# DLRM tower: embedding lookups, pairwise dot products and three-layer top network

A Trainium2 kernel in raw Bass, and a series of changes to it. Each change is traced through the code, then its result is given.

The kernel handles 128-row tiles in pairs. The sync engine loads indices, dense rows, weights and the small tables, and GPSIMD gathers the rows of the features in `GROUPS` other than 0, the dense one. The tensor engine transposes the dense and gathered rows into the two banks of `ps_t`, looks up the `LOOKUP` features with one-hot matmuls, forms the pairwise products in `ps_g` and runs the three layers in `ps_m`. The vector engine empties bank 0 of `ps_t` and builds the one-hot matrices, while the scalar engine empties bank 1 and applies the activations. Every hand-over is an explicit semaphore, and `place` gives each use of `ps_t` after the prologue its bank and the count of evacuations that must come first.

## The inputs

The reference program's inputs, by name, type and shape:

~~~text
r_dense_features: float32 [2048, 128]
ids: int32 [2048, 26]
tbl_0: float32 [1250, 128]
tbl_1: float32 [125000, 128]
tbl_2: float32 [1250, 128]
tbl_3: float32 [1000, 128]
tbl_4: float32 [1250, 128]
tbl_5: float32 [1000, 128]
tbl_6: float32 [1250, 128]
tbl_7: float32 [1250, 128]
tbl_8: float32 [1250, 128]
tbl_9: float32 [1250, 128]
tbl_10: float32 [1000, 128]
tbl_11: float32 [1250, 128]
tbl_12: float32 [1000, 128]
tbl_13: float32 [12500, 128]
tbl_14: float32 [1250, 128]
tbl_15: float32 [1000, 128]
tbl_16: float32 [1000, 128]
tbl_17: float32 [1250, 128]
tbl_18: float32 [1000, 128]
tbl_19: float32 [12500, 128]
tbl_20: float32 [12500, 128]
tbl_21: float32 [1250, 128]
tbl_22: float32 [1250, 128]
tbl_23: float32 [12500, 128]
tbl_24: float32 [12500, 128]
tbl_25: float32 [12500, 128]
W_top1: float32 [607, 512]
b_top1: float32 [512]
W_top2: float32 [512, 256]
b_top2: float32 [256]
W_top3: float32 [256, 1]
~~~

## The kernel

This version passes the check below.

~~~python
import concourse.bass as bass
from concourse import mybir
from contextlib import ExitStack
P = 128
QUAD = 32
def dlrm_tower_kernel(nc, dense, ids, tables, W1, b1, W2, b2, W3, y):
    fp32, fp32r, fp16, i32 = mybir.dt.float32, mybir.dt.float32r, mybir.dt.float16, mybir.dt.int32
    ALU = mybir.AluOpType
    ACT = mybir.ActivationFunctionType
    B, D = dense.shape
    F = len(tables)
    N = F + 1
    H1, H2 = W2.shape
    TILES = B // P
    PAIRS = TILES // 2
    PAIR_ROWS = N * (N - 1) // 2
    LANES = P // QUAD
    MQ = -(-(N - 1) // LANES)
    UNITS = 4
    UG = P // LANES // UNITS
    BANK = 512
    HC1, HC2 = H1 // P, H2 // P
    LOOKUP = (13, 16, 19, 4, 6, 11, 17)
    GROUPS = ((0, 1, 2, 3), (7, 8, 9, 10), (20, 21, 22, 23), (24, 25, 26, 5), (12, 15, 18, 14))
    NG, GROUP, NL = len(GROUPS), len(GROUPS[0]), len(LOOKUP)
    assert sorted(LOOKUP + sum(GROUPS, ())) == list(range(N)) and GROUPS[0][0] == 0
    ROWS = tables[LOOKUP[0] - 1].shape[0]
    assert all(tables[n - 1].shape[0] == ROWS for n in LOOKUP)
    LC = -(-ROWS // P)
    LP = ROWS // LC
    assert LP * LC == ROWS
    JOBS = [(0, 1), (2, 3), (4, 5), (6,)]
    JOB_OF = {x: g for g, job in enumerate(JOBS) for x in job}
    SLOT = {x: job.index(x) for job in JOBS for x in job}
    assert sorted(JOB_OF) == list(range(NL))
    NJ = len(JOBS)
    OHB = 4
    def runs(features):
        out, a = [], 0
        while a < len(features):
            e = a + 1
            step = features[e] - features[a] if e < len(features) else 1
            while e < len(features) and step > 0 and features[e] - features[e - 1] == step:
                e += 1
            out.append((a, features[a], features[e - 1] + 1, step if e > a + 1 else 1, e - a))
            a = e
        return out
    def columns(q):
        return min(MQ, N - 1 - MQ * q)
    def rows_of_chunk(mm):
        return QUAD * sum(mm < columns(q) for q in range(LANES))
    def pair_row(n, m):
        return D + n * (2 * N - n - 1) // 2 + (m - n - 1)
    pair_runs = []
    for n in range(N - 1):
        for q in range(LANES):
            lo = max(0, n - MQ * q)
            if lo < columns(q):
                pair_runs.append((n, lo, columns(q), q))
    def uses_of(jobs):
        first = [("T", 0, k) for k in range(NG)]
        second = [("T", 1, k) for k in range(NG)]
        if not jobs:
            return first + second
        return first + [("J", 0)] + second + [("J", g) for g in range(1, NJ)]
    PRO = [("J", g) for g in range(NJ)]
    STEADY = len(uses_of(True))
    assert len(PRO) % 2 == 0 and STEADY % 2 == 0
    ctx = ExitStack()
    with ctx:
        def sb(name, shape, dt=fp32):
            return ctx.enter_context(nc.sbuf_tensor(name, shape, dt))
        def pb(name, shape):
            return ctx.enter_context(nc.psum_tensor(name, shape, fp32))
        def sem(name):
            return ctx.enter_context(nc.semaphore(name))
        ident = sb("ident", [P, P])
        ident16 = sb("ident16", [P, P], fp16)
        w_dense = sb("w_dense", [D, H1])
        w_dense2 = sb("w_dense2", [D, H1])
        w_pair = sb("w_pair", [P, MQ, H1])
        w2_sb = sb("w2_sb", [P, HC1, H2])
        w3_sb = sb("w3_sb", [P, HC2])
        b1_sb = sb("b1_sb", [P, HC1])
        b2_sb = sb("b2_sb", [P, HC2])
        stage = sb("stage", [LP, 3, LC * D])
        tab_h = sb("tab_h", [LP, NL, LC, D])
        tab_l = sb("tab_l", [LP, NL, LC, D])
        row_i = sb("row_i", [LP, LC], i32)
        row = sb("row", [LP, LC])
        ids_all = sb("ids_all", [P, TILES, F], i32)
        ids16 = sb("ids16", [P, NL, TILES], fp16)
        onehot = sb("onehot", [LP, OHB, LC, 2 * P])
        stash = sb("stash", [D, NL, 2 * P])
        idx = sb("idx", [P, 2, F], i32)
        emb = sb("emb", [P, 2, NG, GROUP, D])
        featT = sb("featT", [D, 2, P, QUAD])
        denseT = sb("denseT", [D, 2, P])
        pairs = sb("pairs", [P, MQ, P])
        h1 = sb("h1", [P, HC1, P])
        h2 = sb("h2", [P, HC2, P])
        y_sb = sb("y_sb", [P, TILES])
        ps_t = pb("ps_t", [P, 2, BANK])
        ps_g = pb("ps_g", [P, 2, UG, P])
        ps_m = pb("ps_m", [P, BANK])
        ps_id = pb("ps_id", [P, 2, 2 * P])
        s_wd, s_wp, s_w2, s_ids = sem("s_wd"), sem("s_wp"), sem("s_w2"), sem("s_ids")
        s_stage = [sem(f"s_stage{x}") for x in range(3)]
        s_gather = [[sem(f"s_gather{b}_{k}") for k in range(NG)] for b in range(2)]
        s_idx = [sem(f"s_idx{b}") for b in range(2)]
        s_dense = [sem(f"s_dense{b}") for b in range(2)]
        s_open = sem("s_open")
        s_out = sem("s_out")
        s_zero, s_zero_feat, s_ident0, s_ident, s_ident16, s_row0, s_row, s_ids16, s_wsum = (
            sem(n) for n in ("s_zero", "s_zero_feat", "s_ident0", "s_ident", "s_ident16", "s_row0", "s_row",
                             "s_ids16", "s_wsum"))
        s_tab_h, s_tab_l = sem("s_tab_h"), sem("s_tab_l")
        s_tr, s_gram, s_p1, s_p2, s_py = (sem(n) for n in ("s_tr", "s_gram", "s_p1", "s_p2", "s_py"))
        s_id, s_looked = sem("s_id"), sem("s_looked")
        s_use_v, s_use_a, s_dt = sem("s_use_v"), sem("s_use_a"), sem("s_dt")
        s_onehot, s_placed = sem("s_onehot"), sem("s_placed")
        s_gram_v, s_gram_a = sem("s_gram_v"), sem("s_gram_a")
        s_h1, s_h2, s_y = sem("s_h1"), sem("s_h2"), sem("s_y")
        block = ctx.enter_context(nc.Block())
        dense_t = dense.rearrange("(p t) d -> t p d", t=TILES)
        ids_t = ids.rearrange("(p t) f -> t p f", t=TILES)
        def unit_move(u, j, q):
            c = columns(q)
            m0 = (N - 1) * j + MQ * q
            s0 = u * UG * LANES + j
            return (pairs[QUAD * q:QUAD * (q + 1), 0:c, s0:s0 + LANES * (UG - 1) + 1:LANES]
                    .rearrange("p m g -> p g m"),
                    ps_g[QUAD * j:QUAD * (j + 1), u % 2, :, m0:m0 + c])
        def group_moves(bank, b, k):
            return [(featT[:, b, :, f0:end:step].rearrange("p s f -> p f s"),
                     ps_t[:, bank, a * P:(a + n) * P].rearrange("p (f s) -> p f s", s=P))
                    for a, f0, end, step, n in runs(GROUPS[k])]
        def stash_moves(b):
            return [(featT[:, b, :, f0:end:step].rearrange("p s f -> p f s"),
                     stash[:, a:a + n, b * P:(b + 1) * P])
                    for a, f0, end, step, n in runs(LOOKUP)]
        def job_move(bank, g):
            n = len(JOBS[g])
            return (stash[:, JOBS[g][0]:JOBS[g][0] + n, :].rearrange("p x s -> p (x s)"),
                    ps_t[:, bank, 0:n * 2 * P])
        def all_pairs(eng, pair):
            pair(0, True, True)
            with eng.Fori(1, PAIRS - 1) as i:
                pair(i, False, True)
            pair(PAIRS - 1, False, False)
        def place(use, i, jobs):
            p = uses_of(jobs).index(use)
            return p % 2, len(PRO) // 2 + STEADY // 2 * i + p // 2
        def transposed(i, b, k):
            return (2 * i + b) * NG + k + 1
        def looked_up(g, r):
            return NL * r + JOBS[g][-1] + 1
        @block.sync
        def _(sp):
            def load_tile(i, b):
                sp.dma_start(idx[:, b, :], ids_t[2 * i + b]).then_inc(s_idx[b], 16)
                sp.dma_start(emb[:, b, 0, 0, :], dense_t[2 * i + b]).then_inc(s_dense[b], 16)
            def load_table(x):
                if x >= 3:
                    sp.wait_ge(s_tab_h, x - 2)
                    sp.wait_ge(s_tab_l, x - 2)
                sp.dma_start(stage[:, x % 3, :],
                             tables[LOOKUP[x] - 1].rearrange("(p c) d -> p (c d)", c=LC)).then_inc(s_stage[x % 3], 16)
            load_tile(0, 0)
            sp.dma_start(ids_all[:], ids.rearrange("(p t) f -> p t f", t=TILES)).then_inc(s_ids, 16)
            load_table(0)
            load_table(1)
            load_tile(0, 1)
            load_table(2)
            sp.dma_start(w_dense[:], W1[0:D, :]).then_inc(s_wd, 16)
            sp.dma_start(w_dense2[:], W1[D + PAIR_ROWS:D + PAIR_ROWS + D, :]).then_inc(s_wd, 16)
            for x in range(3, NL):
                load_table(x)
            sp.wait_ge(s_zero, 1)
            for n, lo, hi, q in pair_runs:
                r = pair_row(n, 1 + MQ * q + lo)
                part = QUAD * q + n
                sp.dma_start(w_pair[part:part + 1, lo:hi, :],
                             W1[r:r + hi - lo, :].rearrange("(a r) h -> a r h", a=1)).then_inc(s_wp, 16)
            sp.dma_start(w2_sb[:], W2.rearrange("(c p) n -> p c n", p=P)).then_inc(s_w2, 16)
            with nc.allow_non_contiguous_dma(reason="bias and last-layer vectors, 4 bytes a partition"):
                sp.dma_start(b1_sb[:], b1.rearrange("(c p) -> p c", p=P)).then_inc(s_w2, 16)
                sp.dma_start(b2_sb[:], b2.rearrange("(c p) -> p c", p=P)).then_inc(s_w2, 16)
                sp.dma_start(w3_sb[:], W3.rearrange("(c p) o -> p (c o)", p=P)).then_inc(s_w2, 16)
            def pair(i, jobs):
                for b in range(2):
                    sp.wait_ge(s_tr, transposed(i - 1, b, NG - 1))
                    load_tile(i, b)
            with sp.Fori(1, PAIRS) as i:
                pair(i, True)
            sp.wait_ge(s_y, TILES)
            sp.dma_start(y.rearrange("(p t) o -> p (t o)", t=TILES), y_sb[:]).then_inc(s_out, 16)
            sp.wait_ge(s_out, 16)
        @block.gpsimd
        def _(pool):
            pool.memset(ident[:], 0.0).then_inc(s_ident0, 1)
            pool.wait_ge(s_ident0, 1)
            pool.affine_select(out=ident[:], in_=ident[:], compare_op=ALU.not_equal, fill=1.0, base=0,
                               pattern=[[-1, P]], channel_multiplier=1).then_inc(s_ident, 1)
            pool.iota(row_i[:], pattern=[[1, LC]], base=0, channel_multiplier=LC).then_inc(s_row0, 1)
            pool.memset(w_pair[:], 0.0).then_inc(s_zero, 1)
            def tile(i, b):
                pool.wait_ge(s_idx[b], 16 * (i + 1))
                pool.sem_inc(s_open, 1)
                for k in range(NG):
                    for x, n in enumerate(GROUPS[k]):
                        if n:
                            pool.indirect_dma_start(
                                emb[:, b, k, x, :], None, tables[n - 1][:, :],
                                bass.IndirectOffsetOnAxis(ap=idx[:, b, n - 1:n], axis=0),
                            ).then_inc(s_gather[b][k], 16)
            for b in range(2):
                tile(0, b)
            with pool.Fori(1, PAIRS) as i:
                for b in range(2):
                    tile(i, b)
        @block.vector
        def _(dve):
            nc.vector.memset(featT[:, :, :, N:QUAD], 0.0).then_inc(s_zero_feat, 1)
            dve.wait_ge(s_row0, 1)
            nc.vector.tensor_copy(row[:], row_i[:]).then_inc(s_row, 1)
            dve.wait_ge(s_ident, 1)
            nc.vector.tensor_copy(ident16[:], ident[:]).then_inc(s_ident16, 1)
            dve.wait_ge(s_ids, 16)
            for x, n in enumerate(LOOKUP):
                nc.vector.tensor_copy(ids16[:, x, :], ids_all[:, :, n - 1]).then_inc(s_ids16, 1)
            dve.wait_ge(s_row, 1)
            def one_hots(x, r):
                dve.wait_ge(s_id, NJ * r + JOB_OF[x] + 1)
                before = NL * r + x - OHB + 1 if x >= OHB else NL * (r - 1) + (x + OHB if x + OHB < NL else x) + 1
                if x >= OHB or not (isinstance(r, int) and r == 0):
                    dve.wait_ge(s_looked, before)
                for c in range(LC):
                    last = nc.vector.tensor_scalar(onehot[:, x % OHB, c, :].bitcast(fp32r), ps_id[0:LP, SLOT[x], :],
                                                   row[:, c:c + 1], None, ALU.is_equal)
                last.then_inc(s_onehot, 1)
            def evacuate(use, i, jobs):
                bank, _ = place(use, i, jobs)
                if bank:
                    return
                if use[0] == "J":
                    dve.wait_ge(s_looked, looked_up(use[1], i + 1))
                    dve.wait_ge(s_placed, 2 * (i + 1))
                    nc.vector.tensor_copy(*job_move(0, use[1])).then_inc(s_use_v, 1)
                    return
                _, b, k = use
                dve.wait_ge(s_tr, transposed(i, b, k))
                if k == 0:
                    nc.vector.tensor_copy(denseT[:, b, :], ps_t[:, 0, 0:P]).then_inc(s_dt, 1)
                for move in group_moves(0, b, k):
                    last = nc.vector.tensor_copy(*move)
                last.then_inc(s_use_v, 1)
            def gram(i, b, units):
                t = 2 * i + b
                for u in units:
                    dve.wait_ge(s_gram, t * UNITS + u + 1)
                    for j in (0, 1):
                        for q in range(LANES):
                            last = nc.vector.tensor_copy(*unit_move(u, j, q))
                    last.then_inc(s_gram_v, 1)
            for g in range(NJ):
                for x in JOBS[g]:
                    one_hots(x, 0)
                for x in JOBS[g]:
                    dve.wait_ge(s_stage[x % 3], 16 * (x // 3 + 1))
                    dve.wait_ge(s_tab_h, x + 1)
                    nc.vector.tensor_tensor(tab_l[:, x].rearrange("p c d -> p (c d)").bitcast(fp32r), stage[:, x % 3, :],
                                            tab_h[:, x].rearrange("p c d -> p (c d)"), ALU.subtract).then_inc(s_tab_l, 1)
                if g % 2:
                    dve.wait_ge(s_looked, looked_up(g - 1, 0))
                    nc.vector.tensor_copy(*job_move(0, g - 1)).then_inc(s_use_v, 1)
            dve.wait_ge(s_wd, 32)
            nc.vector.tensor_tensor(w_dense[:], w_dense[:], w_dense2[:], ALU.add).then_inc(s_wsum, 1)
            def evacuate_tile(i, b, jobs, g):
                for k in range(NG):
                    evacuate(("T", b, k), i, jobs)
                    if jobs and k % 2 == 0 and k // 2 < len(JOBS[g]):
                        one_hots(JOBS[g][k // 2], i + 1)
            def pair(i, first, jobs):
                evacuate_tile(i, 0, jobs, 0)
                if jobs:
                    one_hots(JOBS[1][0], i + 1)
                    evacuate(("J", 0), i, jobs)
                    for x in JOBS[1][1:]:
                        one_hots(x, i + 1)
                gram(i, 0, range(UNITS))
                evacuate_tile(i, 1, jobs, 2)
                if jobs:
                    evacuate(("J", 1), i, jobs)
                    for x in JOBS[3]:
                        one_hots(x, i + 1)
                gram(i, 1, (0, 1))
                if jobs:
                    evacuate(("J", 2), i, jobs)
                gram(i, 1, (2, 3))
                if jobs:
                    evacuate(("J", 3), i, jobs)
            all_pairs(dve, pair)
        @block.scalar
        def _(act):
            for x in range(NL):
                act.wait_ge(s_stage[x % 3], 16 * (x // 3 + 1))
                nc.scalar.copy(tab_h[:, x].rearrange("p c d -> p (c d)").bitcast(fp32r),
                               stage[:, x % 3, :]).then_inc(s_tab_h, 1)
                if x == JOBS[2][-1]:
                    act.wait_ge(s_looked, looked_up(1, 0))
                    nc.scalar.copy(*job_move(1, 1)).then_inc(s_use_a, 1)
            act.wait_ge(s_looked, looked_up(3, 0))
            nc.scalar.copy(*job_move(1, 3)).then_inc(s_use_a, 1)
            act.wait_ge(s_w2, 64)
            def evacuate(use, i, jobs):
                bank, _ = place(use, i, jobs)
                if not bank:
                    return
                if use[0] == "J":
                    act.wait_ge(s_looked, looked_up(use[1], i + 1))
                    act.wait_ge(s_placed, 2 * (i + 1))
                    nc.scalar.copy(*job_move(1, use[1])).then_inc(s_use_a, 1)
                    return
                _, b, k = use
                act.wait_ge(s_tr, transposed(i, b, k))
                if k == 0:
                    nc.scalar.copy(denseT[:, b, :], ps_t[:, 1, 0:P]).then_inc(s_dt, 1)
                for move in group_moves(1, b, k):
                    last = nc.scalar.copy(*move)
                last.then_inc(s_use_a, 1)
            def gram(i, b, units):
                t = 2 * i + b
                for u in units:
                    act.wait_ge(s_gram, t * UNITS + u + 1)
                    for j in (2, 3):
                        for q in range(LANES):
                            last = nc.scalar.copy(*unit_move(u, j, q))
                    last.then_inc(s_gram_a, 1)
            def relu1(t):
                act.wait_ge(s_p1, t + 1)
                for c in range(HC1):
                    last = nc.scalar.activation(h1[:, c, :], ps_m[:, c * P:(c + 1) * P], ACT.Relu,
                                                bias=b1_sb[:, c:c + 1])
                last.then_inc(s_h1, 1)
            def relu2(t):
                act.wait_ge(s_p2, t + 1)
                for c in range(HC2):
                    last = nc.scalar.activation(h2[:, c, :], ps_m[:, c * P:(c + 1) * P], ACT.Relu,
                                                bias=b2_sb[:, c:c + 1])
                last.then_inc(s_h2, 1)
            def take_y(t):
                act.wait_ge(s_py, t + 1)
                nc.scalar.copy(y_sb[:, bass.ds(t, 1)], ps_m[:, HC2 * P:HC2 * P + 1]).then_inc(s_y, 1)
            def pair(i, first, jobs):
                act.wait_ge(s_use_v, len(PRO) // 2 + STEADY // 2 * i)
                act.wait_ge(s_use_a, len(PRO) // 2 + STEADY // 2 * i)
                if not first:
                    act.wait_ge(s_gram, 2 * i * UNITS)
                evacuate(("T", 0, 0), i, jobs)
                evacuate(("T", 0, 1), i, jobs)
                for b in range(2):
                    for move in stash_moves(b):
                        last = nc.scalar.copy(*move)
                    last.then_inc(s_placed, 1)
                for k in range(2, NG):
                    evacuate(("T", 0, k), i, jobs)
                if not first:
                    relu1(2 * i - 1)
                    relu2(2 * i - 1)
                if jobs:
                    evacuate(("J", 0), i, jobs)
                if not first:
                    take_y(2 * i - 1)
                gram(i, 0, range(UNITS))
                for k in range(NG):
                    evacuate(("T", 1, k), i, jobs)
                relu1(2 * i)
                relu2(2 * i)
                if jobs:
                    evacuate(("J", 1), i, jobs)
                take_y(2 * i)
                gram(i, 1, (0, 1))
                if jobs:
                    evacuate(("J", 2), i, jobs)
                gram(i, 1, (2, 3))
                if jobs:
                    evacuate(("J", 3), i, jobs)
            all_pairs(act, pair)
            relu1(TILES - 1)
            relu2(TILES - 1)
            take_y(TILES - 1)
        @block.tensor
        def _(pe):
            pe.wait_ge(s_ident16, 1)
            pe.wait_ge(s_ids16, NL)
            def spread_ids(g, r):
                if g >= 1 or not (isinstance(r, int) and r == 0):
                    pe.wait_ge(s_onehot, NL * r + JOBS[g][0])
                for x in JOBS[g]:
                    for b in range(2):
                        last = nc.tensor.matmul(ps_id[:, SLOT[x], b * P:(b + 1) * P],
                                                ids16[:, x, bass.ds(2 * r + b, 1)].to_broadcast([P, P]),
                                                ident16[:], start=True, stop=True)
                last.then_inc(s_id, 1)
            def lookup(g, r, bank, freed, some=(0, 1)):
                if some[0] == 0 and not (isinstance(freed, int) and freed == 0):
                    pe.wait_ge(s_use_a if bank else s_use_v, freed)
                for x in JOBS[g][some[0]:some[-1] + 1]:
                    if isinstance(r, int) and r == 0:
                        pe.wait_ge(s_tab_h, x + 1)
                        pe.wait_ge(s_tab_l, x + 1)
                    pe.wait_ge(s_onehot, NL * r + x + 1)
                    out = ps_t[:, bank, SLOT[x] * 2 * P:(SLOT[x] + 1) * 2 * P]
                    for c in range(LC):
                        for part in (tab_h, tab_l):
                            last = nc.tensor.matmul(out, part[:, x, c, :].bitcast(fp32r),
                                                    onehot[:, x % OHB, c, :].bitcast(fp32r),
                                                    start=(c == 0 and part is tab_h),
                                                    stop=(c == LC - 1 and part is tab_l))
                    last.then_inc(s_looked, 1)
            def job(g, i, some=(0, 1)):
                bank, freed = place(("J", g), i, True)
                lookup(g, i + 1, bank, freed, some)
            def transposes(i, b, jobs, groups):
                for k in groups:
                    bank, freed = place(("T", b, k), i, jobs)
                    pe.wait_ge(s_use_a if bank else s_use_v, freed)
                    if k == 0:
                        pe.wait_ge(s_dense[b], 16 * (i + 1))
                    pe.wait_ge(s_gather[b][k], 16 * (GROUP - (k == 0)) * (i + 1))
                    for x in range(GROUP):
                        last = nc.tensor.transpose(ps_t[:, bank, x * P:(x + 1) * P], emb[:, b, k, x, :], ident[:])
                    last.then_inc(s_tr, 1)
            def gram(i, b, units, jobs):
                t = 2 * i + b
                if units[0] == 0:
                    for k in (NG - 2, NG - 1):
                        bank, freed = place(("T", b, k), i, jobs)
                        pe.wait_ge(s_use_a if bank else s_use_v, freed + 1)
                    pe.wait_ge(s_placed, t + 1)
                    if isinstance(t, int) and t == 0:
                        pe.wait_ge(s_zero_feat, 1)
                for u in units:
                    if not isinstance(t, int) or t * UNITS + u >= 2:
                        pe.wait_ge(s_gram_v, t * UNITS + u - 1)
                        pe.wait_ge(s_gram_a, t * UNITS + u - 1)
                    for g in range(UG):
                        s0 = (u * UG + g) * LANES
                        last = nc.tensor.matmul(ps_g[:, u % 2, g, 0:LANES * (N - 1)],
                                                featT[:, b, s0:s0 + LANES, :],
                                                featT[:, b, s0:s0 + LANES, 1:N], start=True, stop=True)
                    last.then_inc(s_gram, 1)
            def layer1_ready(t):
                if isinstance(t, int) and t == 0:
                    pe.wait_ge(s_wsum, 1)
                    pe.wait_ge(s_wp, 16 * len(pair_runs))
                    pe.wait_ge(s_w2, 64)
                else:
                    pe.wait_ge(s_y, t)
                pe.wait_ge(s_dt, t + 1)
                pe.wait_ge(s_gram_v, (t + 1) * UNITS)
                pe.wait_ge(s_gram_a, (t + 1) * UNITS)
            def layer1(b, c):
                cols = slice(c * P, (c + 1) * P)
                nc.tensor.matmul(ps_m[:, cols], w_dense[:, cols], denseT[:, b, :], start=True, stop=False)
                for mm in range(MQ):
                    rows = rows_of_chunk(mm)
                    last = nc.tensor.matmul(ps_m[:, cols], w_pair[0:rows, mm, cols], pairs[0:rows, mm, :],
                                            start=False, stop=(mm == MQ - 1))
                if c == HC1 - 1:
                    last.then_inc(s_p1, 1)
            def layer1_and_transposes(t, i, b, jobs):
                transposes(i, b, jobs, (0, 1))
                layer1_ready(t)
                for c in range(HC1):
                    layer1(1 - b, c)
                    if c + 2 < NG:
                        transposes(i, b, jobs, (c + 2,))
            def layer2(t):
                pe.wait_ge(s_h1, t + 1)
                for c2 in range(HC2):
                    for c in range(HC1):
                        last = nc.tensor.matmul(ps_m[:, c2 * P:(c2 + 1) * P], w2_sb[:, c, c2 * P:(c2 + 1) * P],
                                                h1[:, c, :], start=(c == 0), stop=(c == HC1 - 1))
                last.then_inc(s_p2, 1)
            def layer3(t):
                pe.wait_ge(s_h2, t + 1)
                for c2 in range(HC2):
                    last = nc.tensor.matmul(ps_m[:, HC2 * P:HC2 * P + 1], h2[:, c2, :], w3_sb[:, c2:c2 + 1],
                                            start=(c2 == 0), stop=(c2 == HC2 - 1))
                last.then_inc(s_py, 1)
            spread_ids(0, 0)
            for g in range(NJ):
                if g + 1 < NJ:
                    spread_ids(g + 1, 0)
                lookup(g, 0, g % 2, g // 2)
            def pair(i, first, jobs):
                if jobs:
                    spread_ids(0, i + 1)
                if first:
                    transposes(i, 0, jobs, range(NG))
                else:
                    layer1_and_transposes(2 * i - 1, i, 0, jobs)
                if jobs:
                    job(0, i, (0,))
                    spread_ids(1, i + 1)
                if not first:
                    layer2(2 * i - 1)
                if jobs:
                    job(0, i, (1,))
                if not first:
                    layer3(2 * i - 1)
                gram(i, 0, range(UNITS), jobs)
                if jobs:
                    spread_ids(2, i + 1)
                layer1_and_transposes(2 * i, i, 1, jobs)
                if jobs:
                    job(1, i, (0,))
                    spread_ids(3, i + 1)
                layer2(2 * i)
                if jobs:
                    job(1, i, (1,))
                layer3(2 * i)
                gram(i, 1, (0, 1), jobs)
                if jobs:
                    job(2, i)
                gram(i, 1, (2, 3), jobs)
                if jobs:
                    job(3, i)
            all_pairs(pe, pair)
            layer1_ready(TILES - 1)
            for c in range(HC1):
                layer1(1, c)
            layer2(TILES - 1)
            layer3(TILES - 1)
_F = 26
_INS = (['r_dense_features', 'ids'] + [f'tbl_{f}' for f in range(_F)]
        + ['W_top1', 'b_top1', 'W_top2', 'b_top2', 'W_top3'])
def kernel(**inputs):
    import numpy as _np
    import concourse.bacc as _bacc
    from concourse import mybir as _mybir
    from concourse.bass_utils import run_bass_kernel_spmd as _run
    nc = _bacc.Bacc("TRN2", target_bir_lowering=False, num_devices=1)
    arrays, args = {}, []
    for name in _INS:
        a = _np.ascontiguousarray(inputs[name])
        arrays[f"in_{name}_dram"] = a
        args.append(nc.dram_tensor(f"in_{name}_dram", a.shape, _mybir.dt.from_np(a.dtype), kind="ExternalInput").ap())
    batch = inputs['r_dense_features'].shape[0]
    out = nc.dram_tensor("out_0_dram", (batch, 1), _mybir.dt.float32, kind="ExternalOutput").ap()
    dlrm_tower_kernel(nc, args[0], args[1], args[2:2 + _F], *args[2 + _F:], out)
    r = _run(nc, [arrays], core_ids=[0])
    return r.results[0]["out_0_dram"]
~~~

## The check

Each version is built for the chip and then run in the instruction-level simulator with its race detector on. The run must end, and the outputs must be finite and agree with the reference within bounds. A version can fail by a data race (a PSUM bank conflict among them), a semaphore race, a deadlock, NaN or inf, wrong values, a read of memory that it has not written, or a refusal by the build. The simulator fills memory that was never written with NaN and refuses most reads of bytes that still belong to an earlier tile.

## Change 1, to the kernel above

~~~diff
--- before.py
+++ after.py
@@ -20,8 +20,8 @@
     UG = P // LANES // UNITS
     BANK = 512
     HC1, HC2 = H1 // P, H2 // P
-    LOOKUP = (13, 16, 19, 4, 6, 11, 17)
-    GROUPS = ((0, 1, 2, 3), (7, 8, 9, 10), (20, 21, 22, 23), (24, 25, 26, 5), (12, 15, 18, 14))
+    LOOKUP = (13, 16, 19, 4, 11)
+    GROUPS = ((0, 1, 2, 3), (5, 6, 7, 8), (20, 21, 22, 23), (9, 10, 14, 17), (12, 15, 18), (24, 25, 26))
     NG, GROUP, NL = len(GROUPS), len(GROUPS[0]), len(LOOKUP)
     assert sorted(LOOKUP + sum(GROUPS, ())) == list(range(N)) and GROUPS[0][0] == 0
     ROWS = tables[LOOKUP[0] - 1].shape[0]
@@ -29,11 +29,12 @@
     LC = -(-ROWS // P)
     LP = ROWS // LC
     assert LP * LC == ROWS
-    JOBS = [(0, 1), (2, 3), (4, 5), (6,)]
+    JOBS = [(0, 1), (2,), (3,), (4,)]
     JOB_OF = {x: g for g, job in enumerate(JOBS) for x in job}
     SLOT = {x: job.index(x) for job in JOBS for x in job}
     assert sorted(JOB_OF) == list(range(NL))
     NJ = len(JOBS)
+    SHARE = 8
     OHB = 4
     def runs(features):
         out, a = [], 0
@@ -174,10 +175,10 @@
             load_table(2)
             sp.dma_start(w_dense[:], W1[0:D, :]).then_inc(s_wd, 16)
             sp.dma_start(w_dense2[:], W1[D + PAIR_ROWS:D + PAIR_ROWS + D, :]).then_inc(s_wd, 16)
-            for x in range(3, NL):
-                load_table(x)
             sp.wait_ge(s_zero, 1)
-            for n, lo, hi, q in pair_runs:
+            for z, (n, lo, hi, q) in enumerate(pair_runs):
+                if z % SHARE == 0 and 3 + z // SHARE < NL:
+                    load_table(3 + z // SHARE)
                 r = pair_row(n, 1 + MQ * q + lo)
                 part = QUAD * q + n
                 sp.dma_start(w_pair[part:part + 1, lo:hi, :],
@@ -312,7 +313,6 @@
                     nc.scalar.copy(*job_move(1, 1)).then_inc(s_use_a, 1)
             act.wait_ge(s_looked, looked_up(3, 0))
             nc.scalar.copy(*job_move(1, 3)).then_inc(s_use_a, 1)
-            act.wait_ge(s_w2, 64)
             def evacuate(use, i, jobs):
                 bank, _ = place(use, i, jobs)
                 if not bank:
@@ -428,8 +428,8 @@
                     pe.wait_ge(s_use_a if bank else s_use_v, freed)
                     if k == 0:
                         pe.wait_ge(s_dense[b], 16 * (i + 1))
-                    pe.wait_ge(s_gather[b][k], 16 * (GROUP - (k == 0)) * (i + 1))
-                    for x in range(GROUP):
+                    pe.wait_ge(s_gather[b][k], 16 * (len(GROUPS[k]) - (k == 0)) * (i + 1))
+                    for x in range(len(GROUPS[k])):
                         last = nc.tensor.transpose(ps_t[:, bank, x * P:(x + 1) * P], emb[:, b, k, x, :], ident[:])
                     last.then_inc(s_tr, 1)
             def gram(i, b, units, jobs):
~~~

The change cuts LOOKUP from seven features to five, spreads the rest over six GROUPS of four or three, interleaves later table loads with the w_pair loads, and drops the scalar engine's s_w2 wait. Two things are to be checked: whether relu1 and relu2 read b1_sb and b2_sb only after their loads land, and whether transposes covers all six groups with s_gather thresholds that tile reaches.

`relu1(0)` is the first reader of `b1_sb`, and it starts with `act.wait_ge(s_p1, t + 1)`. `s_p1` is raised by the last matmul of `layer1`, and `layer1_ready(0)` puts `pe.wait_ge(s_w2, 64)` ahead of those matmuls. Four loads add 16 each to `s_w2`, so 64 means that all have landed. `relu2` stands behind `relu1` on the same engine. Both biases are ordered through the tensor engine.

The groups hold 4, 4, 4, 4, 3 and 3 features. Per tile `tile` adds 48, 64, 64, 64, 48 and 48, which is `16 * (len(GROUPS[k]) - (k == 0))`, and `group_moves` reads only the columns transposed. `range(NG)` covers all six; `layer1_and_transposes` covers 0 and 1, then `c + 2`, reaching 5 as long as `HC1` is 4, the number of `P`-wide chunks that fill the 512 columns of `ps_m`. `STEADY` is 16, so banks still alternate.

Among 68 `pair_runs`, `z` of 0 and 8 load tables 3 and 4. Their waits of 1 and 2 on `s_tab_h` and `s_tab_l` need no table but 0 and 1, already issued.

Verdict: it passes the check.

Result: the version passed the check.

## Change 2, on top of change 1

~~~diff
--- before.py
+++ after.py
@@ -375,6 +375,8 @@
                 gram(i, 0, range(UNITS))
                 for k in range(NG):
                     evacuate(("T", 1, k), i, jobs)
+                if first:
+                    act.wait_ge(s_w2, 64)
                 relu1(2 * i)
                 relu2(2 * i)
                 if jobs:
@@ -428,8 +430,8 @@
                     pe.wait_ge(s_use_a if bank else s_use_v, freed)
                     if k == 0:
                         pe.wait_ge(s_dense[b], 16 * (i + 1))
-                    pe.wait_ge(s_gather[b][k], 16 * (len(GROUPS[k]) - (k == 0)) * (i + 1))
-                    for x in range(len(GROUPS[k])):
+                    pe.wait_ge(s_gather[b][k], 16 * (GROUP - (k == 0)) * (i + 1))
+                    for x in range(GROUP):
                         last = nc.tensor.transpose(ps_t[:, bank, x * P:(x + 1) * P], emb[:, b, k, x, :], ident[:])
                     last.then_inc(s_tr, 1)
             def gram(i, b, units, jobs):
~~~

The change adds a first-pair s_w2 wait on the scalar engine ahead of relu1, and makes transposes use GROUP for its s_gather threshold and loop count. Two things are to be checked: whether the gathers issued by tile raise s_gather[b][k] to the awaited value for every group, and whether every emb slot that transposes reads has been written.

In this version `GROUPS[4]` is `(12, 15, 18)` and `GROUPS[5]` is `(24, 25, 26)`, while `GROUP` is `len(GROUPS[0])`, 4. `tile(0, 0)` issues one gather per feature of group 4, and each adds 16, so `s_gather[0][4]` stops at 48. For `k` = 4 and `i` = 0 `transposes` awaits `16 * (GROUP - (k == 0)) * (i + 1)`, which is 64. Groups 0 to 3 receive their 48, 64, 64 and 64, so the tensor engine stops at `k` = 4 with `s_tr` at 4.

The next increment could come only from `tile(1, 0)`. It waits for `s_idx[0]` at 32, which needs `load_tile(1, 0)`, and the sync engine holds that load until `s_tr` reaches `transposed(0, 0, 5)`, 6. The fifth and sixth increments belong to groups 4 and 5, behind the stopped wait. The vector engine stands at `s_tr` 5 and the scalar engine at 6, short of the added `s_w2` wait.

No gather writes `emb[:, b, 4, 3, :]`, yet the four-step loop transposes it. The gather wait precedes that loop, so it is met first.

Verdict: it deadlocks.

Result: the version deadlocked.

~~~text
DeadlockException: Deadlock detected!
simulate(): machine quiescent with 26 timeline(s) still parked — deadlock:
  core 0 I-1029: parked on SemWait { wait: SyncWait { sync_type: semaphore, id: 136, ant_name: Some("s_tr"), wait_mode: sem_ge_imm, wait_value: Some(6), wait_reg: None }, receive_overhead_ns: 8 }
  core 0 I-1031: parked on DeviceAcquire { device: Engine { engine: Activation, component: WAIT_STAGE }, role: OTHER, parts: DeviceParts { mask: 65535, mode: 0 } }
  core 0 I-1032: parked on DeviceAcquire { device: Engine { engine: Activation, component: WAIT_STAGE }, role: OTHER, parts: DeviceParts { mask: 65535, mode: 0 } }
  core 0 I-1033: parked on DeviceAcquire { device: Engine { engine: Activation, component: WAIT_STAGE }, role: OTHER, parts: DeviceParts { mask: 65535, mode: 0 } }
[cut]
~~~

## Change 3, on top of change 1

~~~diff
--- before.py
+++ after.py
@@ -375,6 +375,8 @@
                 gram(i, 0, range(UNITS))
                 for k in range(NG):
                     evacuate(("T", 1, k), i, jobs)
+                if first:
+                    act.wait_ge(s_w2, 64)
                 relu1(2 * i)
                 relu2(2 * i)
                 if jobs:
~~~

The change adds a scalar-engine wait for s_w2 to reach 64 in the first pair, just before relu1 of the first tile. Two things are to be checked: whether the sync engine can issue all four s_w2 loads without needing scalar work placed behind that wait, and whether no activation reads b1_sb or b2_sb ahead of it.

The sync engine issues the loads of `w2_sb`, `b1_sb`, `b2_sb` and `w3_sb` ahead of its `Fori`, and each adds 16, 64 in all. Before them it waits for `s_zero`, raised by a GPSIMD memset, and for `s_tab_h` and `s_tab_l` at 1 and 2 in `load_table(3)` and `load_table(4)`. Those `s_tab_h` counts come from the first two copies in the scalar prologue, far ahead of the new wait. The `s_tab_l` counts come from the vector prologue, after `one_hots(0, 0)` and `one_hots(1, 0)`, which wait only for `spread_ids(0, 0)`. No scalar work behind the wait feeds the four loads.

`first` is the Python value `True` only in `pair(0, True, True)`, so the wait is emitted once. In that pair `relu1(2 * i - 1)` and `relu2(2 * i - 1)` are skipped by `if not first`, which leaves `relu1(0)` behind the wait as the first reader of `b1_sb`; `relu2(0)` follows for `b2_sb`. `relu1(0)` also waits for `s_p1`, which the tensor engine raises only after its own `pe.wait_ge(s_w2, 64)`.

Verdict: it passes the check.

Result: the version passed the check.

## Change 4, to the kernel above

~~~diff
--- before.py
+++ after.py
@@ -174,14 +174,15 @@
             load_table(2)
             sp.dma_start(w_dense[:], W1[0:D, :]).then_inc(s_wd, 16)
             sp.dma_start(w_dense2[:], W1[D + PAIR_ROWS:D + PAIR_ROWS + D, :]).then_inc(s_wd, 16)
-            for x in range(3, NL):
-                load_table(x)
             sp.wait_ge(s_zero, 1)
-            for n, lo, hi, q in pair_runs:
+            share = -(-len(pair_runs) // (NL - 3))
+            for z, (n, lo, hi, q) in enumerate(pair_runs):
                 r = pair_row(n, 1 + MQ * q + lo)
                 part = QUAD * q + n
                 sp.dma_start(w_pair[part:part + 1, lo:hi, :],
                              W1[r:r + hi - lo, :].rearrange("(a r) h -> a r h", a=1)).then_inc(s_wp, 16)
+                if z % share == share // 2:
+                    load_table(3 + z // share)
             sp.dma_start(w2_sb[:], W2.rearrange("(c p) n -> p c n", p=P)).then_inc(s_w2, 16)
             with nc.allow_non_contiguous_dma(reason="bias and last-layer vectors, 4 bytes a partition"):
                 sp.dma_start(b1_sb[:], b1.rearrange("(c p) -> p c", p=P)).then_inc(s_w2, 16)
~~~

The change moves the load_table calls for the fourth and later tables into the w_pair loop, one near the middle of each share of pair_runs. Two things are to be checked: whether the condition on z issues every table from 3 to NL - 1 exactly once and in order, and whether the s_tab_h and s_tab_l waits inside the loop can be met without loads queued behind them.

`pair_runs` has 7 + 14 + 21 + 26 = 68 entries, from the limits `n` < 7, 14, 21 and 26 for the four values of `q`. `NL - 3` is 4, so `share` is 17 and `share // 2` is 8. The condition holds at `z` = 8, 25, 42 and 59, where `3 + z // share` gives 3, 4, 5 and 6. Each remaining table is issued once, in order.

These calls wait for `s_tab_h` and `s_tab_l` at 1, 2, 3 and 4. Counts 1 to 3 rest on tables 0 to 2, issued before the loop. Count 4 rests on table 3, issued at `z` = 8. The scalar engine makes its first four `tab_h` copies after waiting only for `s_stage`. The vector engine's first four subtracts follow, two by two, the one-hots of jobs 0 and 1, which need `spread_ids` of those jobs and `ids_all`, loaded early.

Nothing in that chain reads `w_pair` or awaits `s_w2`. `s_zero`, now ahead of the later tables, comes from a GPSIMD memset that needs no table. The four `s_w2` loads follow the loop, so the scalar engine's wait for 64 is met.

Verdict: it passes the check.

Result: the version passed the check.
